# A change to a kernel

A Trainium2 kernel in Tile for eight cores. Each change is traced through the code before it is run; then its result is given, and at the end why.

## The inputs

From the reference program:

~~~python
kernel_name = 'mk_recurrent_d1_jaxref_r8_bebc3c'
~~~

The reference program's inputs, by name, type and shape, before any split over the cores:

~~~text
L0_attn_x: bfloat16 [16, 512, 128]
L0_attn_norm_gamma: bfloat16 [128]
L0_attn_norm_beta: bfloat16 [128]
L0_attn_in_w: bfloat16 [128, 512]
L0_attn_in_b: bfloat16 [512]
L0_attn_dw_w: bfloat16 [256, 7]
L0_attn_dw_b: bfloat16 [256]
L0_attn_log_decay: bfloat16 [256]
L0_attn_mix_w: bfloat16 [256, 256]
L0_attn_mix_b: bfloat16 [256]
L0_attn_out_w: bfloat16 [256, 128]
L0_attn_out_b: bfloat16 [128]
L0_ffn_Wr: bfloat16 [128, 8]
L0_ffn_Wg: bfloat16 [8, 128, 512]
L0_ffn_Wu: bfloat16 [8, 128, 512]
L0_ffn_Wd: bfloat16 [8, 512, 128]
~~~

## The kernel

This version passes the check below. Lines that stand in the diff are not repeated here, as marked.

~~~python
# ... lines 1 to 3 stand in the diff
from concourse.masks import make_identity, make_upper_triangular
F32 = mybir.dt.float32
BF = mybir.dt.bfloat16
I32 = mybir.dt.int32
ACT = mybir.ActivationFunctionType
OP = mybir.AluOpType
AX = mybir.AxisListType
ET = mybir.EngineType
NE, HID, T, KC = 8, 512, 512, 7
CAP = 104
EPS = 1e-5
DSCALE = float(1.0 / (12.0 ** 0.5))
def input_shard_spec():
    return {"L0_attn_x": (("core_a", "core_b", "hbm"), None, None)}
def kernel(tc, ins, outs):
    groups = [list(range(8))]
    with (
        tc.sbuf_pool(name="const", bufs=1) as cp,
        tc.sbuf_pool(name="work", bufs=3) as kp,
        tc.psum_pool(name="ps", bufs=1) as pp,
    ):
        recv = cp.tile([128, 16, 512], BF, name="recv")
        with tc.collective(replica_groups=groups, sems=3, shared_outs=[recv[:]]) as cc:
            Kern(tc, ins, outs[0], cc, recv, cp, kp, pp).run()
class Kern:
    def __init__(self, tc, ins, out, cc, recv, cp, kp, pp):
        self.tc, self.nc, self.ins, self.out = tc, tc.nc, ins, out
        self.cc, self.recv, self.cp, self.kp, self.pp = cc, recv, cp, kp, pp
    def t(self, shape, dt, name):
        return self.cp.tile(shape, dt, name=name)
    def mm(self):
        return self.pp.tile([128, 512], F32, name="mm", tag="mm", bufs=4)
# ... lines 36 to 46 stand in the diff
        self.X = t([128, 8, 128], BF, "X")
        for s in range(2):
            (D if s == 0 else S).dma_start(out=self.X[:, 4 * s : 4 * s + 4, :], in_=ins["L0_attn_x"][s].rearrange("(p n) c -> p n c", n=4))
        def vec(nm, k, eng):
            v = t([128, k], BF, "v_" + nm)
            eng.dma_start(out=v[:], in_=ins["L0_attn_" + nm][:].rearrange("(k p) -> p k", p=128))
            return v
        self.inw = t([128, 512], BF, "inw")
        D.dma_start(out=self.inw[:], in_=ins["L0_attn_in_w"][:, :])
        self.wr = t([128, NE], BF, "wr")
# ... lines 57 to 69 stand in the diff
        self.oub = t([128, 128], BF, "oub")
        D.dma_start(out=self.oub[:], in_=ins["L0_attn_out_b"][:].partition_broadcast(128))
        self.wg, self.wu, self.wd = [], [], []
        for e in range(NE):
            a, b, d = t([128, HID], BF, f"wg{e}"), t([128, HID], BF, f"wu{e}"), t([128, 4, 128], BF, f"wd{e}")
            D.dma_start(out=a[:], in_=ins["L0_ffn_Wg"][e])
            D.dma_start(out=b[:], in_=ins["L0_ffn_Wu"][e])
            D.dma_start(out=d[:], in_=ins["L0_ffn_Wd"][e].rearrange("(p k) c -> p k c", k=4))
            self.wg.append(a)
            self.wu.append(b)
            self.wd.append(d)
# ... lines 81 to 326 stand in the diff
        pt = self.trp()
        for i in range(k):
            P.transpose(pt[0:CAP, i, :], self.Gw[:, n0 + i, e, :], self.ident[:])
        V.tensor_copy(self.GT[:, e, n0:n1, :], pt[0:CAP, 0:k, :])
    def experts(self, n0, n1):
        nc, kp = self.nc, self.kp
# ... lines 333 to 340 stand in the diff
                for j in range(2):
                    n = n0 + 2 * g + j
                    P.matmul(px[:, g * CAP : g * CAP + CAP], self.xn1[:, n, :], self.G[:, n, :, e], start=(j == 0), stop=(j == 1))
            xg = kp.tile([128, 2 * CAP], BF, name="xg")
            S.copy(xg[:, 0:W], px[:, 0:W])
            return xg
        def up(e, xg):
            h = kp.tile([128, 4, 2 * CAP], BF, name="h")
            nk = 2 if ng == 2 else 4
            for kk in range(4 // nk):
                pg, pu = self.mm(), self.mm()
                for ps, w in ((pg, self.wg[e]), (pu, self.wu[e])):
                    for j in range(nk):
                        P.matmul(ps[:, j * W : j * W + W], w[:, nk * kk + j : HID : 4], xg[:, 0:W], start=True, stop=True)
                sl = kp.tile([128, 4 * CAP], BF, name="sl")
                S.activation(sl[:, 0 : nk * W], pg[:, 0 : nk * W], ACT.Silu)
                V.tensor_tensor(h[:, nk * kk : nk * kk + nk, 0:W], pu[:, 0 : nk * W].rearrange("p (j w) -> p j w", j=nk),
                                sl[:, 0 : nk * W].rearrange("p (j w) -> p j w", j=nk), OP.mult)
            return h
        def down(e, h):
            pe = self.sm()
            for g in range(ng):
                for k in range(4):
                    P.matmul(pe[0:CAP, g * 128 : g * 128 + 128], h[:, k, g * CAP : g * CAP + CAP], self.wd[e][:, k, :], start=(k == 0), stop=(k == 3))
            eo = kp.tile([CAP, 2, 128], BF, name="eo")
# ... lines 366 to 371 stand in the diff
                    P.matmul(acc[:, i * 128 : i * 128 + 128], self.GT[:, e, n0 + i, :], eo[:, g, :], start=False, stop=(e == NE - 1 and i == n1 - n0 - 1))
        xg = gather(0)
        pd = ps = None
        for e in range(NE):
# ... lines 376 to 383 stand in the diff
            if pd is not None:
# ... lines 385 to 393 stand in the diff
        o = self.t([128, k, 128], BF, f"o{n0}")
        V.tensor_tensor(o[:], self.sr[:, n0:n1, :], sg[:, 0:k, :], OP.mult)
        V.tensor_tensor(o[:], o[:], self.X[:, n0:n1, :], OP.add)
        self.o = o
        yield
    def send(self, o, n0, n1, idx, last):
        tc, nc, cc, recv, out = self.tc, self.nc, self.cc, self.recv, self.out
        s, a, b = n0 // 4, n0 % 4, (n1 - 1) % 4 + 1
        eng = [ET.Pool, ET.SP] + ([ET.Activation] if last else [])
        for arm in tc.SwitchCoreId(eng):
            me = arm.logical % 8
            base = arm.logical - me
            phys0 = logical_to_physical_core_id(base, arm.node_id_4)
            if me:
                p0 = PhysicalAddress.from_phys(phys0 % 128, node_id=arm.node_id_4)
                cc.remote_dma(
                    recv[:, 2 * me + s, a * 128 : b * 128],
                    o[:].rearrange("p n c -> p (n c)"),
                    remote_sem=cc.sems[idx],
                    pid=p0.pnc,
                    routing_id=p0.rid,
                    dma_engine_mask=get_dma_mask_from_physical(int(arm) % 128, phys0 % 128),
                )
            else:
                ov = out[:, :, :].rearrange("q (p n) c -> p q n c", n=4)
                nc.sync.dma_start(out=ov[:, s, a:b, :], in_=o[:])
                if idx == 0:
                    cc.wait_entry_barrier(synchronizes=[recv[:]])
                inc = 0
                for r in range(1, 8):
                    pr = logical_to_physical_core_id(base + r, arm.node_id_4) % 128
                    inc += bin(get_dma_mask_from_physical(pr, phys0 % 128)).count("1")
                cc.wait_inc(cc.sems[idx], inc, acquire=[recv[:]])
                for r in range(1, 8):
                    (nc.scalar if last and r % 2 == 0 else nc.sync).dma_start(
                        out=ov[:, 2 * r + s, a:b, :], in_=recv[:, 2 * r + s, a * 128 : b * 128].rearrange("p (n c) -> p n c", c=128))
    def warm(self, n):
        ps = self.mm()
# ... lines 432 to 468 stand in the diff
~~~

## The check

Each version is built for the chip and then run in the instruction-level simulator with its race detector on. The run must end, and the outputs must be finite and agree with the reference within bounds. A version can fail by a data race, a semaphore race, a deadlock, NaN or inf, wrong values, a read of memory that it has not written, or a refusal by the build. The simulator fills memory that was never written with NaN and refuses most reads of bytes that still belong to an earlier tile. Tile gives a tile its slot at its first write; tiles of one tag take their slots in the order in which the code first writes them, while other ready work may be reordered; a deadlock over slots is found when the kernel is built. The race detector takes semaphore waits and drains, with what follows from them, as order. Queue order serves between TensorE's matmuls and transposes, except in the row-tile case below; on another engine it does not order a compute instruction's write after an earlier compute instruction's read, whatever the distance. It also counts as data races, when nothing orders them, two engines on one PSUM bank and 32-partition quadrant, reads included; two matmuls from different row tiles of one tiling mode into one bank and quadrant; and two Pool instructions in which different Q7 cores both read or both write the same 16 partitions, the cores being counted from each operand's start partition. A wait on an engine's compute instruction covers its earlier compute instructions. Most reads of SBUF or PSUM bytes last written under another tensor's name are refused, padding included.

## Change 1, to the kernel above

~~~diff
--- before.py
+++ after.py
@@ -1,3 +1,4 @@
+import concourse.bass as bass
 import concourse.tile as tile
 from concourse import mybir
 from concourse.libnrt import get_dma_mask_from_physical, logical_to_physical_core_id, PhysicalAddress
@@ -36,11 +37,9 @@
     def sm(self):
         return self.pp.tile([128, 512], F32, name="sm", tag="sm", bufs=2)
     def trp(self):
-        if not hasattr(self, "trb"):
-            self.trb = self.pp.tile([128, 2, 4, 128], BF, name="trb", tag="tr", bufs=1)
-            self.tri = 0
-        self.tri ^= 1
-        return self.trb[:, self.tri]
+        return self.pp.tile([128, 4, 128], BF, name="trp", tag="tr", bufs=1)
+    def mmt(self):
+        return self.pp.tile([128, 4, 128], BF, name="mmt", tag="mm", bufs=4)
     def load(self):
         nc, ins, t = self.nc, self.ins, self.t
         S, D = nc.scalar, nc.sync
@@ -57,13 +56,13 @@
         S.dma_start(out=self.wr[:], in_=ins["L0_ffn_Wr"][:, :])
         self.gam = vec("norm_gamma", 1, D)
         self.bet = vec("norm_beta", 1, D)
+        self.inb = vec("in_b", 4, D)
         self.dww = t([128, 2, KC], BF, "dww")
-        S.dma_start(out=self.dww[:], in_=ins["L0_attn_dw_w"][:, :].rearrange("(m p) k -> p m k", p=128))
-        self.inb = vec("in_b", 4, D)
-        self.ldc = vec("log_decay", 2, S)
+        D.dma_start(out=self.dww[:], in_=ins["L0_attn_dw_w"][:, :].rearrange("(m p) k -> p m k", p=128))
+        self.ldc = vec("log_decay", 2, D)
         self.mxw = t([128, 2, 256], BF, "mxw")
         D.dma_start(out=self.mxw[:], in_=ins["L0_attn_mix_w"][:, :].rearrange("(m p) k -> p m k", p=128))
-        self.dwb = vec("dw_b", 2, S)
+        self.dwb = vec("dw_b", 2, D)
         self.mxb = vec("mix_b", 2, D)
         self.ouw = t([128, 2, 128], BF, "ouw")
         D.dma_start(out=self.ouw[:], in_=ins["L0_attn_out_w"][:, :].rearrange("(m p) k -> p m k", p=128))
@@ -81,246 +80,268 @@
     def consts(self):
         nc, t = self.nc, self.t
         G, V, S = nc.gpsimd, nc.vector, nc.scalar
-        warm = t([128, 1], F32, "warm")
-        V.memset(warm[:], 0.0)
-        S.activation(warm[:], warm[:], ACT.Silu)
         self.zer = t([128, 512], BF, "zer")
         V.memset(self.zer[:], 0.0)
+        wm = t([128, 1], F32, "wm")
+        V.memset(wm[:], 0.0)
+        S.activation(wm[:], wm[:], ACT.Silu)
+        self.ones = t([128, 128], BF, "ones")
+        V.memset(self.ones[:], 1.0)
         self.ident = t([128, 128], BF, "ident")
         make_identity(nc, self.ident[:])
         self.tie = t([128, NE], F32, "tie")
         G.iota(self.tie[:], [[-1, NE]], base=NE, channel_multiplier=0, allow_small_or_imprecise_dtypes=True)
         self.ltri = t([128, 128], BF, "ltri")
         make_upper_triangular(nc, self.ltri[:], 1.0, diag=False)
-        self.ones = t([128, 128], BF, "ones")
-        V.memset(self.ones[:], 1.0)
         self.iota = t([128, CAP, NE], BF, "iota")
         G.iota(self.iota[:], [[1, CAP], [0, NE]], base=1, channel_multiplier=0, allow_small_or_imprecise_dtypes=True)
         self.accD = t([128, 8, 128], BF, "accD")
-        G.memset(self.accD[:], 0.0)
-    def prep(self):
-        nc, t = self.nc, self.t
-        G, V, S, P = nc.gpsimd, nc.vector, nc.scalar, nc.tensor
-        self.inws = t([128, 512], BF, "inws")
-        V.tensor_scalar(self.inws[:], self.inw[:], self.gam[:, 0:1], None, OP.mult)
-        ps = self.sm()
-        for j in range(4):
-            P.matmul(ps[:, j : j + 1], self.inw[:, j * 128 : (j + 1) * 128], self.bet[:, 0:1], start=True, stop=True)
-        self.ub = t([128, 4], F32, "ub")
-        V.tensor_tensor(self.ub[:], ps[:, 0:4], self.inb[:], OP.add)
-        self.ubh = t([128, 2], F32, "ubh")
-        V.tensor_scalar(self.ubh[:], self.ub[:, 0:2], 0.5, None, OP.mult)
-        th = t([128, 2], F32, "thd")
-        S.activation(th[:], self.ldc[:], ACT.Tanh, scale=0.5)
-        self.dec = t([128, 2], F32, "dec")
-        V.tensor_scalar(self.dec[:], th[:], 0.5, 0.5, OP.mult, OP.add)
-    def prep2(self):
-        nc, t = self.nc, self.t
-        G, V, S, P = nc.gpsimd, nc.vector, nc.scalar, nc.tensor
-        dwf = t([128, 2, KC], F32, "dwf")
-        V.tensor_copy(dwf[:], self.dww[:])
-        self.diag = t([128, 2, KC, 128], BF, "diag")
-        for m in range(2):
-            for k in range(KC):
-                (G if m else V).tensor_scalar(self.diag[:, m, k, :], self.ident[:], dwf[:, m, k : k + 1], None, OP.mult)
-        self.cbias = t([128, 2], F32, "cbias")
-        V.tensor_tensor(self.cbias[:], self.dwb[:], self.mxb[:], OP.add)
-        self.ouwh = t([128, 2, 128], BF, "ouwh")
-        G.tensor_scalar(self.ouwh[:], self.ouw[:], 0.5, None, OP.mult)
-    def ln_tiles(self):
-        t = self.t
         self.st = t([128, 8, 6], F32, "st")
         self.mv = t([128, 8, 2], F32, "mv")
         self.rr = t([128, 2, 8], F32, "rr")
         self.nmr = t([128, 8], F32, "nmr")
         self.xn1 = t([128, 8, 128], BF, "xn1")
         self.xn2 = t([128, 8, 128], BF, "xn2")
-    def ln(self, s):
-        nc, t = self.nc, self.t
-        G, V, S, P = nc.gpsimd, nc.vector, nc.scalar, nc.tensor
+        self.xT = t([128, 8, 128], BF, "xT")
+        self.sr = t([128, 8, 128], BF, "sr")
+        self.xo = t([128, 8, 128], BF, "xo")
+        self.G = t([128, 8, CAP, NE], BF, "G")
+        self.Gw = t([128, 8, NE, CAP], BF, "Gw")
+        self.GT = t([CAP, NE, 8, 128], BF, "GT")
+        self.vb = [t([128, 2, T + 8], BF, f"vb{s}") for s in range(2)]
+        for s in range(2):
+            V.memset(self.vb[s][:, :, 0:8], 0.0)
+        self.diag = t([128, 2, KC, 128], BF, "diag")
+        self.dwf = t([128, 2, KC], F32, "dwf")
+        self.dec = t([128, 2], F32, "dec")
+        self.thd = t([128, 2], F32, "thd")
+        self.cbias = t([128, 2], F32, "cbias")
+        self.inws = t([128, 512], BF, "inws")
+        self.ub = t([128, 4], F32, "ub")
+        self.ubh = t([128, 2], F32, "ubh")
+        self.cs = t([128, NE], F32, "cs")
+        self.ouwh = t([128, 2, 128], BF, "ouwh")
+    def mix(self, a, b):
+        for i in range(max(len(a), len(b))):
+            if i < len(a):
+                a[i]()
+            if i < len(b):
+                b[i]()
+    def stats(self, s):
+        V = self.nc.vector
+        r = range(4 * s, 4 * s + 4)
+        return [lambda n=n: V.bn_stats(self.st[:, n, :], self.X[:, n, :]) for n in r] + [
+            lambda n=n: V.bn_aggr(self.mv[:, n, :], self.st[:, n, :]) for n in r]
+    def rstd(self, s):
+        V, t = self.nc.vector, self.t
         a = slice(4 * s, 4 * s + 4)
-        for n in range(4 * s, 4 * s + 4):
-            V.bn_stats(self.st[:, n, :], self.X[:, n, :])
-        for n in range(4 * s, 4 * s + 4):
-            V.bn_aggr(self.mv[:, n, :], self.st[:, n, :])
         var = self.mv[:, a, 1]
-        ve = t([128, 2, 4], F32, f"ve{s}")
-        V.tensor_scalar(ve[:, 0, :], var, EPS, None, OP.add)
-        V.scalar_tensor_tensor(ve[:, 1, :], ve[:, 0, :], EPS, var, OP.mult, OP.add)
-        y = t([128, 2, 4], F32, f"ynr{s}")
-        w = t([128, 2, 4], F32, f"wnr{s}")
-        V.tensor_scalar(y[:].bitcast(I32), ve[:].bitcast(I32), -0.5, 1596981241.0, OP.mult, OP.add)
+        ve, y, w = (t([128, 2, 4], F32, f"{k}{s}") for k in ("ve", "ynr", "wnr"))
+        L = [
+            lambda: V.tensor_scalar(ve[:, 0, :], var, EPS, None, OP.add),
+            lambda: V.scalar_tensor_tensor(ve[:, 1, :], ve[:, 0, :], EPS, var, OP.mult, OP.add),
+            lambda: V.tensor_scalar(y[:].bitcast(I32), ve[:].bitcast(I32), -0.5, 1596981241.0, OP.mult, OP.add),
+        ]
         for it, (ca, cb) in enumerate(((-0.703952253, 1.681914091), (-0.5, 1.5))):
-            V.scalar_tensor_tensor(w[:], y[:], ca, y[:], OP.mult, OP.mult)
-            V.tensor_tensor(w[:], w[:], ve[:], OP.mult)
-            V.scalar_tensor_tensor(self.rr[:, :, a] if it == 1 else y[:], w[:], cb, y[:], OP.add, OP.mult)
-        for n in range(4 * s, 4 * s + 4):
-            V.tensor_scalar(self.xn2[:, n, :], self.X[:, n, :], self.mv[:, n, 0:1], self.rr[:, 1, n : n + 1], OP.subtract, OP.mult)
-    def ln1(self, s):
+            o = self.rr[:, :, a] if it == 1 else y[:]
+            L += [
+                lambda ca=ca: V.scalar_tensor_tensor(w[:], y[:], ca, y[:], OP.mult, OP.mult),
+                lambda: V.tensor_tensor(w[:], w[:], ve[:], OP.mult),
+                lambda cb=cb, o=o: V.scalar_tensor_tensor(o, w[:], cb, y[:], OP.add, OP.mult),
+            ]
+        return L
+    def norm2(self, s):
+        V = self.nc.vector
+        return [lambda n=n: V.tensor_scalar(self.xn2[:, n, :], self.X[:, n, :], self.mv[:, n, 0:1], self.rr[:, 1, n : n + 1], OP.subtract, OP.mult)
+                for n in range(4 * s, 4 * s + 4)]
+    def norm1(self, s):
         V, S = self.nc.vector, self.nc.scalar
         a = slice(4 * s, 4 * s + 4)
         V.scalar_tensor_tensor(self.nmr[:, a], self.mv[:, a, 0], -1.0, self.rr[:, 0, a], OP.mult, OP.mult)
         for n in range(4 * s, 4 * s + 4):
             S.activation(self.xn1[:, n, :], self.X[:, n, :], ACT.Identity, bias=self.nmr[:, n : n + 1], scale=self.rr[:, 0, n : n + 1])
-    def raw_t(self):
-        nc, t = self.nc, self.t
-        S, P = nc.scalar, nc.tensor
-        self.xT = t([128, 8, 128], BF, "xT")
-        for s in range(2):
-            px = self.trp()
-            for n in range(4):
-                P.transpose(px[:, n, :], self.X[:, 4 * s + n, :], self.ident[:])
-            S.copy(self.xT[:, 4 * s : 4 * s + 4, :], px[:])
-    def router(self):
-        nc, t = self.nc, self.t
-        G, V, S, P = nc.gpsimd, nc.vector, nc.scalar, nc.tensor
-        pcs = self.sm()
-        P.matmul(pcs[:, 0:NE], self.ones[:], self.wr[:], start=True, stop=True)
-        cs = t([128, NE], F32, "cs")
-        V.tensor_copy(cs[:], pcs[:, 0:NE])
+        self.nc.gpsimd.tensor_tensor(self.xo[:, a, :], self.xn1[:, a, :], self.oub[:].unsqueeze(1).to_broadcast([128, 4, 128]), OP.add)
+    def raw_t(self, s):
+        S, P = self.nc.scalar, self.nc.tensor
+        px = self.mmt()
+        for n in range(4):
+            P.transpose(px[:, n, :], self.X[:, 4 * s + n, :], self.ident[:])
+        S.copy(self.xT[:, 4 * s : 4 * s + 4, :], px[:])
+    def prep(self):
+        V, S, P = self.nc.vector, self.nc.scalar, self.nc.tensor
+        ps = self.sm()
+        for j in range(4):
+            P.matmul(ps[:, j : j + 1], self.inw[:, j * 128 : (j + 1) * 128], self.bet[:, 0:1], start=True, stop=True)
+        P.matmul(ps[:, 8 : 8 + NE], self.ones[:], self.wr[:], start=True, stop=True)
+        S.activation(self.thd[:], self.ldc[:], ACT.Tanh, scale=0.5)
+        L = [
+            lambda: V.tensor_tensor(self.ub[:], ps[:, 0:4], self.inb[:], OP.add),
+            lambda: V.tensor_copy(self.cs[:], ps[:, 8 : 8 + NE]),
+            lambda: V.tensor_scalar(self.ubh[:], self.ub[:, 0:2], 0.5, None, OP.mult),
+            lambda: V.tensor_copy(self.dwf[:], self.dww[:]),
+            lambda: V.tensor_scalar(self.dec[:], self.thd[:], 0.5, 0.5, OP.mult, OP.add),
+        ]
+        return L
+    def diags(self, m, eng):
+        return [lambda k=k: eng.tensor_scalar(self.diag[:, m, k, :], self.ident[:], self.dwf[:, m, k : k + 1], None, OP.mult) for k in range(KC)]
+    def logits(self):
+        P = self.nc.tensor
         plg = self.sm()
         for n in range(8):
             P.matmul(plg[:, n * NE : n * NE + NE], self.xT[:, n, :], self.wr[:], start=True, stop=True)
+        self.plg = plg
+    def route1(self):
+        V, t = self.nc.vector, self.t
         sh = [128, 8, NE]
-        lg = t(sh, F32, "lg")
-        V.tensor_tensor(lg[:], self.mv[:, :, 0].unsqueeze(2).to_broadcast(sh), cs[:].unsqueeze(1).to_broadcast(sh), OP.mult)
-        V.tensor_tensor(lg[:], plg[:, 0 : 8 * NE].rearrange("p (n e) -> p n e", e=NE), lg[:], OP.subtract)
+        self.sh = sh
+        lg, lg2 = t(sh, F32, "lg"), t(sh, F32, "lg2")
         tb = self.tie[:].unsqueeze(1).to_broadcast(sh)
+        L = [
+            lambda: V.tensor_tensor(lg[:], self.mv[:, :, 0].unsqueeze(2).to_broadcast(sh), self.cs[:].unsqueeze(1).to_broadcast(sh), OP.mult),
+            lambda: V.tensor_tensor(lg[:], self.plg[:, 0 : 8 * NE].rearrange("p (n e) -> p n e", e=NE), lg[:], OP.subtract),
+        ]
         def first_max(src, sfx):
-            m = t([128, 8], F32, f"m{sfx}")
-            V.tensor_reduce(m[:], src, AX.X, OP.max)
-            eq = t(sh, F32, f"eq{sfx}")
-            V.tensor_tensor(eq[:], src, m[:].unsqueeze(2).to_broadcast(sh), OP.is_equal)
-            V.tensor_tensor(eq[:], eq[:], tb, OP.mult)
-            q = t([128, 8], F32, f"q{sfx}")
-            V.tensor_reduce(q[:], eq[:], AX.X, OP.max)
-            oh = t(sh, F32, f"oh{sfx}")
-            V.tensor_tensor(oh[:], tb, q[:].unsqueeze(2).to_broadcast(sh), OP.is_equal)
-            return m, oh
-        m1, o1 = first_max(lg[:], "a")
-        lg2 = t(sh, F32, "lg2")
-        V.scalar_tensor_tensor(lg2[:], o1[:], -3.0e38, lg[:], OP.mult, OP.add)
-        m2, o2 = first_max(lg2[:], "b")
-        A = t(sh, BF, "A")
-        V.tensor_tensor(A[:], o1[:], o2[:], OP.add)
-        pos = self.sm()
+            m, q = t([128, 8], F32, f"m{sfx}"), t([128, 8], F32, f"q{sfx}")
+            eq, oh = t(sh, F32, f"eq{sfx}"), t(sh, F32, f"oh{sfx}")
+            return m, oh, [
+                lambda: V.tensor_reduce(m[:], src, AX.X, OP.max),
+                lambda: V.tensor_tensor(eq[:], src, m[:].unsqueeze(2).to_broadcast(sh), OP.is_equal),
+                lambda: V.tensor_tensor(eq[:], eq[:], tb, OP.mult),
+                lambda: V.tensor_reduce(q[:], eq[:], AX.X, OP.max),
+                lambda: V.tensor_tensor(oh[:], tb, q[:].unsqueeze(2).to_broadcast(sh), OP.is_equal),
+            ]
+        self.m1, self.o1, la = first_max(lg[:], "a")
+        self.m2, self.o2, lb = first_max(lg2[:], "b")
+        self.A = t(sh, BF, "A")
+        L += la + [lambda: V.scalar_tensor_tensor(lg2[:], self.o1[:], -3.0e38, lg[:], OP.mult, OP.add)] + lb
+        L += [lambda: V.tensor_tensor(self.A[:], self.o1[:], self.o2[:], OP.add)]
+        return L
+    def place(self):
+        V, P, t = self.nc.vector, self.nc.tensor, self.t
+        A = self.A
+        pos, cnt = self.sm(), self.sm()
         posv = pos[:, 0:64].rearrange("p (n e) -> p n e", e=NE)
         P.matmul(pos[:, 0:64], self.ltri[:], A[:].rearrange("p n e -> p (n e)"), start=True, stop=False)
         P.matmul(posv[:, 1::2, :], self.ones[:], A[:, 0::2, :], start=False, stop=True)
-        cnt = self.sm()
         cntv = cnt[:, 0:32].rearrange("p (n e) -> p n e", e=NE)
         P.matmul(cntv, self.ones[:], A[:, 0::2, :], start=True, stop=False)
         P.matmul(cntv, self.ones[:], A[:, 1::2, :], start=False, stop=True)
-        self.pm = t(sh, BF, "pm")
-        V.scalar_tensor_tensor(self.pm[:], posv, 1.0, A[:], OP.add, OP.mult)
+        self.pm = t(self.sh, BF, "pm")
         cmx = t([128, 1], F32, "cmx")
-        V.tensor_reduce(cmx[:], cnt[:, 0:32], AX.X, OP.max)
         self.flag = t([1, 1], I32, "flag")
-        V.tensor_scalar(self.flag[:], cmx[0:1, :], float(CAP), None, OP.is_gt)
-        df = t([128, 8], F32, "df")
-        V.tensor_tensor(df[:], m1[:], m2[:], OP.subtract)
-        V.tensor_tensor(df[:], df[:], self.rr[:, 0, :], OP.mult)
-        th = t([128, 8], F32, "thw")
+        return [
+            lambda: V.scalar_tensor_tensor(self.pm[:], posv, 1.0, A[:], OP.add, OP.mult),
+            lambda: V.tensor_reduce(cmx[:], cnt[:, 0:32], AX.X, OP.max),
+            lambda: V.tensor_scalar(self.flag[:], cmx[0:1, :], float(CAP), None, OP.is_gt),
+        ]
+    def weights(self):
+        V, S, G, t, sh = self.nc.vector, self.nc.scalar, self.nc.gpsimd, self.t, self.sh
+        df, th = t([128, 8], F32, "df"), t([128, 8], F32, "thw")
+        w1, w2 = t([128, 8], F32, "w1"), t([128, 8], F32, "w2")
+        G.tensor_tensor(df[:], self.m1[:], self.m2[:], OP.subtract)
+        G.tensor_tensor(df[:], df[:], self.rr[:, 0, :], OP.mult)
         S.activation(th[:], df[:], ACT.Tanh, scale=0.5)
-        w1, w2 = t([128, 8], F32, "w1"), t([128, 8], F32, "w2")
-        V.tensor_scalar(w1[:], th[:], 0.5, 0.5, OP.mult, OP.add)
-        V.tensor_scalar(w2[:], th[:], -0.5, 0.5, OP.mult, OP.add)
-        G.tensor_tensor(o1[:], o1[:], w1[:].unsqueeze(2).to_broadcast(sh), OP.mult)
-        G.tensor_tensor(o2[:], o2[:], w2[:].unsqueeze(2).to_broadcast(sh), OP.mult)
+        G.tensor_scalar(w1[:], th[:], 0.5, 0.5, OP.mult, OP.add)
+        G.tensor_scalar(w2[:], th[:], -0.5, 0.5, OP.mult, OP.add)
+        G.tensor_tensor(self.o1[:], self.o1[:], w1[:].unsqueeze(2).to_broadcast(sh), OP.mult)
+        G.tensor_tensor(self.o2[:], self.o2[:], w2[:].unsqueeze(2).to_broadcast(sh), OP.mult)
         self.cw = t(sh, BF, "cw")
-        G.tensor_tensor(self.cw[:], o1[:], o2[:], OP.add)
-        self.G = t([128, 8, CAP, NE], BF, "G")
-        self.Gw = t([128, 8, NE, CAP], BF, "Gw")
-        self.GT = t([CAP, NE, 8, 128], BF, "GT")
-    def onehot(self, n):
-        V, G = self.nc.vector, self.nc.gpsimd
-        sh = [128, CAP, NE]
-        V.tensor_tensor(self.G[:, n], self.iota[:], self.pm[:, n, :].unsqueeze(1).to_broadcast(sh), OP.is_equal)
-        G.tensor_tensor(self.Gw[:, n].rearrange("p e j -> p j e"), self.G[:, n], self.cw[:, n, :].unsqueeze(1).to_broadcast(sh), OP.mult)
-    def attn_tiles(self):
-        t = self.t
-        self.xnT = [t([128, T], BF, f"xnT{s}") for s in range(2)]
-        self.vb = [t([128, 2, T + 8], BF, f"vb{s}") for s in range(2)]
-        self.sr = t([128, 8, 128], BF, "sr")
-        self.xo = t([128, 8, 128], BF, "xo")
-        for s in range(2):
-            self.nc.vector.memset(self.vb[s][:, :, 0:8], 0.0)
-    def attn(self, s):
-        nc, t = self.nc, self.t
-        G, V, S, P = nc.gpsimd, nc.vector, nc.scalar, nc.tensor
-        pt = self.trp()
+        G.tensor_tensor(self.cw[:], self.o1[:], self.o2[:], OP.add)
+    def inproj(self, s):
+        S, P, t = self.nc.scalar, self.nc.tensor, self.t
+        pt = self.mmt()
         for n in range(4):
             P.transpose(pt[:, n, :], self.xn2[:, 4 * s + n, :], self.ident[:])
-        xnT, vb = self.xnT[s], self.vb[s]
-        S.copy(xnT[:].rearrange("c (p n) -> c p n", n=4), pt[:, 0:4, :].rearrange("c n p -> c p n"))
+        xnT = t([128, T], BF, f"xnT{s}")
+        S.copy(xnT[:].rearrange("c (p n) -> c p n", n=4), pt[:].rearrange("c n p -> c p n"))
         tg = t([128, 2, T], BF, f"tg{s}")
-        sc = t([128, 2, T], BF, f"sc{s}")
         for m in range(2):
             pv = self.mm()
             P.matmul(pv[:], self.inws[:, 256 + m * 128 : 384 + m * 128], xnT[:], start=True, stop=True)
-            S.activation(vb[:, m, 8:], pv[:], ACT.Identity, bias=self.ub[:, 2 + m : 3 + m])
-            V.tensor_tensor_scan(sc[:, m, :], self.dec[:, m : m + 1].to_broadcast([128, T]), vb[:, m, 8:], 0.0, OP.mult, OP.add)
+            S.activation(self.vb[s][:, m, 8:], pv[:], ACT.Identity, bias=self.ub[:, 2 + m : 3 + m])
         for m in range(2):
             pg = self.mm()
             P.matmul(pg[:], self.inws[:, m * 128 : 128 + m * 128], xnT[:], start=True, stop=True)
             S.activation(tg[:, m, :], pg[:], ACT.Tanh, bias=self.ubh[:, m : m + 1], scale=0.5)
-        self.st_at = (tg, sc, vb)
-    def attn_out(self, s):
-        nc, t = self.nc, self.t
-        G, V, S, P = nc.gpsimd, nc.vector, nc.scalar, nc.tensor
-        tg, sc, vb = self.st_at
-        tg1 = t([128, 2, T], BF, f"tg1{s}")
-        V.tensor_scalar(tg1[:], tg[:], 1.0, None, OP.add)
-        a = slice(4 * s, 4 * s + 4)
-        G.tensor_tensor(self.xo[:, a, :], self.xn1[:, a, :], self.oub[:].unsqueeze(1).to_broadcast([128, 4, 128]), OP.add)
-        gv = t([128, 2, T], BF, f"gv{s}")
+        return tg
+    def scan(self, s):
+        V, t = self.nc.vector, self.t
+        sc = t([128, 2, T], BF, f"sc{s}")
+        return sc, [lambda m=m: V.tensor_tensor_scan(sc[:, m, :], self.dec[:, m : m + 1].to_broadcast([128, T]), self.vb[s][:, m, 8:], 0.0, OP.mult, OP.add)
+                    for m in range(2)]
+    def conv(self, s):
+        P = self.nc.tensor
+        pcs = []
         for m in range(2):
             pc = self.mm()
             for k in range(KC):
-                P.matmul(pc[:], self.diag[:, m, k, :], vb[:, m, 2 + k : 2 + k + T], start=(k == 0), stop=False)
+                P.matmul(pc[:], self.diag[:, m, k, :], self.vb[s][:, m, 2 + k : 2 + k + T], start=(k == 0), stop=False)
+            pcs.append(pc)
+        return pcs
+    def mixin(self, pcs, sc):
+        P = self.nc.tensor
+        for m in range(2):
             for q in range(2):
-                P.matmul(pc[:], self.mxw[:, q, m * 128 : m * 128 + 128], sc[:, q, :], start=False, stop=(q == 1))
-            V.scalar_tensor_tensor(gv[:, m, :], pc[:], self.cbias[:, m : m + 1], tg1[:, m, :], OP.add, OP.mult)
+                P.matmul(pcs[m][:], self.mxw[:, q, m * 128 : m * 128 + 128], sc[:, q, :], start=False, stop=(q == 1))
+    def gate(self, s, pcs, tg):
+        V, t = self.nc.vector, self.t
+        gv = t([128, 2, T], BF, f"gv{s}")
+        return gv, [lambda: V.tensor_scalar(tg[:], tg[:], 1.0, None, OP.add)] + [
+            lambda m=m: V.scalar_tensor_tensor(gv[:, m, :], pcs[m][:], self.cbias[:, m : m + 1], tg[:, m, :], OP.add, OP.mult) for m in range(2)]
+    def yproj(self, s, gv):
+        V, P = self.nc.vector, self.nc.tensor
         py = self.mm()
         for n in range(4):
             for m in range(2):
                 P.matmul(py[:, n * 128 : n * 128 + 128], gv[:, m, n:T:4], self.ouwh[:, m, :], start=(m == 0), stop=(m == 1))
-        V.tensor_tensor(self.sr[:, a, :], py[:].rearrange("p (n c) -> p n c", n=4), self.xo[:, a, :], OP.add)
+        a = slice(4 * s, 4 * s + 4)
+        return [lambda: V.tensor_tensor(self.sr[:, a, :], py[:].rearrange("p (n c) -> p n c", n=4), self.xo[:, a, :], OP.add)]
+    def onehot(self, n):
+        V = self.nc.vector
+        return lambda: V.tensor_tensor(self.G[:, n], self.iota[:], self.pm[:, n, :].unsqueeze(1).to_broadcast([128, CAP, NE]), OP.is_equal)
+    def wonehot(self, n):
+        self.nc.gpsimd.tensor_tensor(self.Gw[:, n], self.G[:, n].rearrange("p j e -> p e j"), self.cw[:, n, :].unsqueeze(2).to_broadcast([128, NE, CAP]), OP.mult)
     def overflow(self):
-        tc, nc, t = self.tc, self.nc, self.t
-        G, V, S, P = nc.gpsimd, nc.vector, nc.scalar, nc.tensor
-        fv = nc.values_load(self.flag[0:1, 0:1], engines=[ET.PE, ET.DVE, ET.Activation], min_val=0, max_val=1,
+        tc, nc, t, ins = self.tc, self.nc, self.t, self.ins
+        V, S, P, D, G = nc.vector, nc.scalar, nc.tensor, nc.sync, nc.gpsimd
+        fv = nc.values_load(self.flag[0:1, 0:1], min_val=0, max_val=1,
                             skip_runtime_bounds_check_because="a comparison writes 0 or 1")
         cwo = t([128, 8, NE], F32, "cwo")
-        x1T = t([128, T], BF, "x1T")
-        acc = t([128, 4, 128], F32, "accf")
+        cwe = t([128, 8], F32, "cwe")
+        x1T = t([128, 2, 4, 128], BF, "x1T")
+        acc = t([128, 8, 128], F32, "accf")
         hh = t([128, 4, T], BF, "hh")
         sl = t([128, T], BF, "slo")
+        a, b, d = t([128, HID], BF, "wgo"), t([128, HID], BF, "wuo"), t([128, 4, 128], BF, "wdo")
         with tc.If(fv > 0, preferred_fallthrough_block=False):
             V.scalar_tensor_tensor(cwo[:], self.pm[:], float(CAP), self.cw[:], OP.is_gt, OP.mult)
+            V.memset(acc[:], 0.0)
             for s in range(2):
-                p1 = self.trp()
+                p1 = self.mmt()
                 for n in range(4):
                     P.transpose(p1[:, n, :], self.xn1[:, 4 * s + n, :], self.ident[:])
-                V.tensor_copy(x1T[:], p1[:, 0:4, :].rearrange("c n p -> c (n p)"))
-                for e in range(NE):
+                V.tensor_copy(x1T[:, s], p1[:])
+            with tc.For_i(0, NE) as e:
+                D.dma_start(out=a[:], in_=ins["L0_ffn_Wg"][bass.ds(e, 1)].rearrange("o c h -> c (o h)"))
+                D.dma_start(out=b[:], in_=ins["L0_ffn_Wu"][bass.ds(e, 1)].rearrange("o c h -> c (o h)"))
+                D.dma_start(out=d[:], in_=ins["L0_ffn_Wd"][bass.ds(e, 1)].rearrange("o (p k) c -> p (o k) c", k=4))
+                V.tensor_copy(cwe[:], cwo[:, :, bass.ds(e, 1)].rearrange("p n o -> p (n o)"))
+                for s in range(2):
+                    xr = x1T[:, s].rearrange("c n p -> c (n p)")
                     for k in range(4):
                         pg, pu = self.mm(), self.mm()
-                        P.matmul(pg[:], self.wg[e][:, k:HID:4], x1T[:], start=True, stop=True)
-                        P.matmul(pu[:], self.wu[e][:, k:HID:4], x1T[:], start=True, stop=True)
+                        P.matmul(pg[:], a[:, k:HID:4], xr, start=True, stop=True)
+                        P.matmul(pu[:], b[:, k:HID:4], xr, start=True, stop=True)
                         S.activation(sl[:], pg[:], ACT.Silu)
                         V.tensor_tensor(hh[:, k, :], pu[:], sl[:], OP.mult)
                     pe = self.mm()
                     for n in range(4):
                         for k in range(4):
-                            P.matmul(pe[:, n * 128 : n * 128 + 128], hh[:, k, n * 128 : n * 128 + 128], self.wd[e][:, k, :], start=(k == 0), stop=(k == 3))
+                            P.matmul(pe[:, n * 128 : n * 128 + 128], hh[:, k, n * 128 : n * 128 + 128], d[:, k, :], start=(k == 0), stop=(k == 3))
                     for n in range(4):
-                        w = cwo[:, 4 * s + n, e : e + 1]
-                        if e == 0:
-                            V.tensor_scalar(acc[:, n, :], pe[:, n * 128 : n * 128 + 128], w, None, OP.mult)
-                        else:
-                            V.scalar_tensor_tensor(acc[:, n, :], pe[:, n * 128 : n * 128 + 128], w, acc[:, n, :], OP.mult, OP.add)
-                V.tensor_copy(self.accD[:, 4 * s : 4 * s + 4, :], acc[:])
+                        q = 4 * s + n
+                        V.scalar_tensor_tensor(acc[:, q, :], pe[:, n * 128 : n * 128 + 128], cwe[:, q : q + 1], acc[:, q, :], OP.mult, OP.add)
+            V.tensor_copy(self.accD[:], acc[:])
     def gt(self, n0, n1, e):
         V, P = self.nc.vector, self.nc.tensor
         k = n1 - n0
@@ -333,8 +354,7 @@
         G, V, S, P = nc.gpsimd, nc.vector, nc.scalar, nc.tensor
         ng = (n1 - n0) // 2
         W = ng * CAP
-        acc = self.pp.tile([128, 512], F32, name="acc", tag="acc", bufs=1)
-        P.matmul(acc[:, 0 : (n1 - n0) * 128], self.ident[:], self.zer[:, 0 : (n1 - n0) * 128], start=True, stop=False)
+        box = []
         def gather(e):
             px = self.sm()
             for g in range(ng):
@@ -366,6 +386,12 @@
             S.copy(eo[:, 0:ng, :], pe[0:CAP, 0 : ng * 128].rearrange("p (g c) -> p g c", g=ng))
             return eo
         def scatter(e, eo):
+            if not box:
+                box.append(self.pp.tile([128, 512], F32, name="acc", tag="acc", bufs=1))
+                P.matmul(box[0][:, 0 : (n1 - n0) * 128], self.ident[:], self.zer[:, 0 : (n1 - n0) * 128], start=True, stop=False)
+            acc = box[0]
+            if e == 4:
+                P.matmul(acc[:, 0 : (n1 - n0) * 128], self.ident[:], self.accD[:, n0:n1, :].rearrange("p n c -> p (n c)"), start=False, stop=False)
             for g in range(ng):
                 for j in range(2):
                     i = 2 * g + j
@@ -376,8 +402,6 @@
             nx = gather(e + 1) if e + 1 < NE else None
             h = up(e, xg)
             self.gt(n0, n1, e)
-            if e == 4:
-                P.matmul(acc[:, 0 : (n1 - n0) * 128], self.ident[:], self.accD[:, n0:n1, :].rearrange("p n c -> p (n c)"), start=False, stop=False)
             if ps is not None:
                 scatter(*ps)
                 ps = None
@@ -385,9 +409,9 @@
                 ps = (pd[0], down(*pd))
             pd, xg = (e, h), nx
             yield
-        if ps is not None:
-            scatter(*ps)
+        scatter(*ps)
         scatter(pd[0], down(*pd))
+        acc = box[0]
         sg = self.t([128, 4, 128], BF, f"sg{n0}")
         k = n1 - n0
         S.activation(sg[:, 0:k, :], acc[:, 0 : k * 128].rearrange("p (n c) -> p n c", n=k), ACT.Silu, scale=DSCALE)
@@ -432,37 +456,80 @@
         for _ in range(n):
             self.nc.tensor.matmul(ps[:], self.zer[:, 0:128], self.zer[:], start=True, stop=True)
     def run(self):
+        with self.tc.manual_schedule(engines={ET.PE, ET.Activation, ET.DVE, ET.Pool}):
+            self.go()
+    def go(self):
+        V, G = self.nc.vector, self.nc.gpsimd
+        def each(L):
+            for f in L:
+                f()
         self.load()
         self.consts()
-        self.ln_tiles()
-        self.attn_tiles()
         self.warm(8)
-        self.raw_t()
-        self.ln(0)
-        self.prep()
-        self.attn(0)
-        self.ln(1)
-        self.router()
-        self.prep2()
-        self.ln1(0)
-        self.ln1(1)
-        self.attn_out(0)
+        each(self.stats(0))
+        self.raw_t(0)
+        self.raw_t(1)
+        pre = self.prep()
+        self.logits()
+        inws = lambda: V.tensor_scalar(self.inws[:], self.inw[:], self.gam[:, 0:1], None, OP.mult)
+        st1 = self.stats(1)
+        self.mix(self.rstd(0), [inws] + st1[:4] + pre[:3] + st1[4:])
+        each(self.norm2(0))
+        tg0 = self.inproj(0)
+        self.mix(self.rstd(1), pre[3:] + self.diags(0, V))
+        each(self.norm2(1))
+        each(self.diags(1, G))
+        G.tensor_tensor(self.cbias[:], self.dwb[:], self.mxb[:], OP.add)
+        G.tensor_scalar(self.ouwh[:], self.ouw[:], 0.5, None, OP.mult)
+        G.memset(self.accD[:], 0.0)
+        sc0, f_sc0 = self.scan(0)
+        each(f_sc0)
+        tg1 = self.inproj(1)
+        pc0 = self.conv(0)
+        self.norm1(0)
+        self.norm1(1)
+        r = self.route1()
+        self.mixin(pc0, sc0)
+        gv0, f_gv0 = self.gate(0, pc0, tg0)
+        self.mix(r, f_gv0)
+        pl = self.place()
+        each(pl)
+        pc1 = self.conv(1)
+        self.weights()
+        f_y0 = self.yproj(0, gv0)
+        sc1, f_sc1 = self.scan(1)
+        each(f_sc1)
+        each(f_y0)
+        for n in range(4):
+            self.onehot(n)()
+            self.wonehot(n)
+        self.mixin(pc1, sc1)
+        gv1, f_gv1 = self.gate(1, pc1, tg1)
+        each(f_gv1)
+        each(self.yproj(1, gv1))
         self.overflow()
-        self.attn(1)
-        for n in range(4):
-            self.onehot(n)
-        self.attn_out(1)
-        for n in range(4, 8):
-            self.onehot(n)
+        hot = [(lambda n=n: (self.onehot(n)(), self.wonehot(n))) for n in range(4, 8)]
         pieces = [(0, 4), (4, 6), (6, 8)]
-        late = None
+        late = prev = None
         for i, (n0, n1) in enumerate(pieces):
             it = self.experts(n0, n1)
+            next(it)
+            if prev is not None:
+                next(prev)
+                late = (self.o, *pieces[i - 1])
             next(it)
             next(it)
             if late is not None:
                 self.send(*late, i - 1, False)
-            for _ in it:
-                pass
-            late = (self.o, n0, n1)
-        self.send(*late, len(pieces) - 1, True)
+                late = None
+            for e in range(3, NE):
+                if hot:
+                    hot.pop(0)()
+                next(it)
+            prev = it
+        next(prev)
+        self.send(self.o, *pieces[-1], len(pieces) - 1, True)
+    def warm(self, n):
+        ps = self.mm()
+        for _ in range(n):
+            self.nc.tensor.matmul(ps[:], self.zer[:, 0:128], self.zer[:], start=True, stop=True)
~~~

### Trace

1. Hunks in order.
 - `import concourse.bass as bass` is added.
 - `trp()` becomes a fresh [128,4,128] BF tile, tag "tr", bufs=1. `mmt()` is a BF tile in tag "mm", bufs=4.
 - `load`: the dww, ldc and dwb DMAs move to SP.
 - `consts`: allocates many const tiles and sets the vb pad columns 0:8.
 - Stats, rstd, router, gate and conv become lists of lambdas. `place`, `weights`, `inproj`, `scan`, `conv`, `mixin` and `yproj` replace `attn`/`router`.
 - `overflow`: values_load on default engines, and a `For_i` over experts with DMA-loaded weights.
 - `experts`: `acc` is made lazily in `scatter`, and the accD matmul moves there.
 - `run`: `manual_schedule` over PE, ACT, DVE and Pool, with the pieces interleaved through generators. `warm` is defined again.

2. PSUM total: mm 4, sm 2, tr 1, acc 1 makes 8 banks. A BF [128,4,128] tile is 1 KiB, padded to one bank. The Trainium skill gives 8 banks of 2 KiB, so it fits exactly.

3. With engines in code order, can slots of "mm" cycle? First writes in order: warm 1, raw_t 2 and 3, inproj(0) pt 4, pv 5 and 6, pg 7 and 8, inproj(1) pt 9, pv 10 and 11, pg 12 and 13, conv(0) 14 and 15, conv(1) 16 and 17, py 18 and 19. Tile 5 reuses warm's bank, which has no reader. Tiles 6 and 7 reuse raw_t's, read by `S.copy(self.xT...)`, issued earlier. Tile 14 reuses 10, read by the vb activation. Tile 16 reuses 12, read by the tg activation. Tile 18 reuses 14, read by gate(0), which `self.mix(r, f_gv0)` issues before `yproj(0, gv0)`. Tile 19 reuses 15, the same. Every release precedes its reuse in code order.

4. "sm": prep's ps, logits' plg, then pos and cnt. pos reuses ps, read by `pre[:3]` (ub and cs) in the first mix. cnt reuses plg, read by route1's second lambda, all of which runs before `place()`. Later px and pe are each followed at once by their ACT copies. Closed.

5. Cross-engine cycles in the front part.
 - PE's conv(0) needs diag[:,1] from Pool. Pool needs `self.dwf`, DVE `pre[3]`, issued in the second mix before `each(self.diags(1, G))`.
 - DVE's scan0 needs vb[0] from ACT. ACT needs ub and ubh, which are in `pre[:3]` of the first mix, before `inproj(0)`.
 - DVE's gate(0) needs PE's mixin, which needs sc0, earlier on DVE.
 - PE's place needs A, the last lambda of r. gate(0), mixed in, waits only on mixin, which stands on PE before place.
 - After that f_sc1, f_y0, onehot 0..3 and f_gv1 on DVE wait on conv(1), yproj(0) and mixin(1), in PE order; mixin(1) needs sc1, already earlier.
 No edge points backward.

6. Lambda capture: do late-bound names give wrong values? Loop variables are defaults (`n=n`, `k=k`, `ca=ca`, `cb=cb, o=o`). Others are per-call locals (`w`, `ve`, `m`, `eq`, `q`, `oh`). In rstd, `y`, `w` and `ve` are not rebound. `first_max` makes new locals per call. Closed.

7. mix lengths: rstd is 3+6=9 items. The partner is 1+4+3+4=12, so its tail runs too and stats(1) ends before rstd(1). bn_aggr for 4..7 follows its bn_stats. In the second mix the partner's first items are dwf then dec, then 7 diags, so dwf precedes diags. route1 has 2+5+1+5+1=14 items in dependency order: A last, lg2 before the second first_max.

8. Operands: VectorE may take at most one tensor from PSUM, the Trainium skill's PSUM page says. ub: ps and inb. lg: plg and lg. gate: pcs and tg. sr: py and xo. pm: posv and A. One each. Pool operands in weights, wonehot, cbias, ouwh and xo are all SBUF, so its ban on PSUM holds.

9. Accumulation bits: conv opens groups with `start=(k == 0)` and mixin ends them. Could another start in that bank intervene? Nothing is issued on PE between conv(0) and mixin of pc0 (place, which uses sm, comes after it), and between conv(1) and mixin of pc1 only yproj(0) is, whose py is a separate tile from pc1's two (it uses slot of 14 after gate). In prep, separate start=True columns share a bank, but no column is accumulated twice; data stays when bits are cleared.

10. Reads of written bytes: vb columns 0:8 are memset and 8: written; conv reads from 2+k. Each slice of xn1, xn2, rr, mv and st is filled before its use. Transposes fill `pt[0:CAP, 0:k]`, exactly what the copy reads. px of raw_t is filled with all 4 blocks. acc is zeroed over (n1-n0)*128 columns by a start=True matmul, and sg reads only those.

11. Generators: each `experts` yields 8 times in its loop and once after the epilogue. Piece 0: three `next`, then e=3..7 five more, making 8. At i=1: `next(it)` (e=0 of piece 1), then `next(prev)`, the ninth, which finishes scatter(6), down(7), scatter(7), sets self.o and yields. No StopIteration. The final `next(prev)` is piece 2's ninth.

12. acc has bufs=1: does piece 1 write it before piece 0's sg read is issued? Piece 1's first `scatter` comes at e=2, the third next, since ps is set at e=1. The epilogue with `S.activation(sg...)` came after the first next. Lazy `box` makes this order safe; it closes.

13. work pool, bufs=3: at the crossing, h(7) of piece 0 waits while h(0) of piece 1 is written; xg 0 and 1 of piece 1 are live; eo(6) is live. At most two or so per tag, each released by work already issued. "tr" at one bank: each copy into GT is issued right after its transposes.

14. One-hots: `hot` holds n=4..7 and pops at e=3,4,5,6 of piece 0, before piece 1's gather(0) reads G[4], G[5]. wonehot's views are [128,NE,CAP] on all three operands, matching Gw's layout. cw was issued in weights earlier.

15. send: late indices 0 at i=1, 1 at i=2, 2 at the end, with pieces (0,4), (4,6), (6,8). Pool has no one-hot work after piece 0, so a Pool wait there holds nothing needed.

16. accD: memset on Pool, conditionally overwritten in overflow, read at scatter(4) of every piece. It is added once per piece with start=False onto set bits. x1T is written before the loop, and a, b, d and cwe are written before use in each trip. pg, pu and pe are read within the trip, and the loop's default back edge drains before the next DMA. Weight views agree: d uses `(p k)` with k=4, and a uses `k:HID:4`. Is a merge such as `"p n o -> p (n o)"` with o of size 1 and stride 8 on n accepted? A size-1 dim carries no stride, so the pattern is expressible; no printed line refuses it. The default engine list of values_load covers the loop's engines as far as can be read.

17. Space: new const tiles are the 3 KiB of expert weights and the small cwe; x1T grows by 1 KiB and accf by 2 KiB, while tg1 (two 2 KiB tiles) goes. Growth is small.

18. Forecast: no fault found. The riskiest new access is the single acc bank shared across interleaved pieces, closed by the lazy allocation at e=2 after `next(prev)`. Remaining doubt lies in the dynamic loop inside the If under the manual schedule. A pass is expected.

Verdict before the run: it passes the check (chance of passing: 73 in 100).

### Result

The version passed the check.

## Why change 1 passed

A near version read memory that it had not written, or went out of bounds:

~~~text
concourse.bass_interp.WorkerFailure: Worker process crashed during simulation: 1 (exit code 1), 2 (exit code 1), 3 (exit code 1), 4 (exit code 1), 5 (exit code 1), 6 (exit code 1), 7 (exit code 1), 8 (exit code 1)
Worker 1 raised RuntimeError: Attempt to read data for sbuf tensor ub_228 (id: 72) accessed memory that's uninitialized
(The other workers' errors are in this exception's `raised`, and on stderr.)
~~~

From that version to this one:

~~~diff
--- before.py
+++ after.py
@@ -473,8 +473,9 @@
         self.logits()
         inws = lambda: V.tensor_scalar(self.inws[:], self.inw[:], self.gam[:, 0:1], None, OP.mult)
-        self.mix(self.rstd(0), [inws] + self.stats(1))
+        st1 = self.stats(1)
+        self.mix(self.rstd(0), [inws] + st1[:4] + pre[:3] + st1[4:])
         each(self.norm2(0))
         tg0 = self.inproj(0)
-        self.mix(self.rstd(1), pre + self.diags(0, V))
+        self.mix(self.rstd(1), pre[3:] + self.diags(0, V))
         each(self.norm2(1))
         each(self.diags(1, G))
~~~

The easiest place to break was the order in which `self.ub` and `self.ubh` are traced. `inproj(0)` reads them as biases, in `bias=self.ub[:, 2 + m : 3 + m]` and `bias=self.ubh[:, m : m + 1]`. Their writers are only lambdas in the list that `prep()` returns, so nothing is written until a `mix` calls them.

The near version ran all of `pre` in the second mix, after `tg0 = self.inproj(0)`. The read then stood in the code ahead of the write. Tile orders a read after the writes traced before it, so there was no write to wait for. The message names `ub_228` as uninitialized; the reader is likely the vb activation in `inproj(0)`.

The passing version calls `[inws] + st1[:4] + pre[:3] + st1[4:]` in the first mix. There `pre[0]` writes ub, `pre[1]` cs and `pre[2]` ubh, all before `inproj(0)`. What stays in `pre[3:]` is dwf and dec: dwf comes ahead of the diags that read it, and dec ahead of `self.scan(0)`.

The deciding rule, that a read of unwritten bytes is refused, comes from the check and the message; the order comes from the code.

On a chip. No chip run of this version is shown, and a pass in the simulator leaves that open.

The trace in hindsight. The forecast was right. Step 5 decided it: "ACT needs ub and ubh, which are in `pre[:3]` of the first mix, before `inproj(0)`", which is exactly what the near version lacked.

Step 5 also has false words: "f_sc1, f_y0, onehot 0..3 and f_gv1 on DVE wait on conv(1), yproj(0) and mixin(1)". Of these only f_y0 and f_gv1 wait on TensorE results. f_sc1 reads vb[1] from ScalarE and dec, and onehot reads pm and iota. Its words that gate(0) "waits only on mixin" are too narrow as well: gate(0) also reads tg from ScalarE and cbias from Pool, both issued earlier. The step's conclusion stands.

Step 1 counts conv among the parts that "become lists of lambdas". `conv` issues its matmuls at once and returns the PSUM tiles; the scan is what became such a list.

Step 18 put the main risk on the acc bank; the near run failed at ub instead.

Step 13's "two or so per tag" and step 16's reading of the default engine list were guesses. The pass shows that three buffers were enough in this check and that the build accepted the engine list and the loop inside the If. Nothing printed shows whether the If was taken in the run.

To carry over. When straight code is turned into lists of lambdas that run later, find for each tile the call that actually runs its writer, and check that it stands before the first traced reader.
